# A change to a kernel

A Trainium2 kernel in raw Bass. Each change is traced through the code before it is run; then its result is given, and at the end why.

## The inputs

From the reference program:

~~~python
kernel_name = 'mk_gnn_ffn_d1_gnn_r32_0107b0'
~~~

The reference program's inputs, by name, type and shape:

~~~text
x: float32 [625, 256]
src: int32 [20000]
dst: int32 [20000]
L0_gnn_W0: float32 [512, 256]
L0_gnn_b0: float32 [256]
L0_gnn_W1: float32 [512, 256]
L0_gnn_b1: float32 [256]
L0_gnn_W2: float32 [512, 256]
L0_gnn_b2: float32 [256]
L0_gnn_Wf: float32 [1024, 256]
L0_gnn_bf: float32 [256]
L0_ffn_Wg: float32 [256, 8]
L0_ffn_bg: float32 [8]
L0_ffn_W1: float32 [8, 256, 512]
L0_ffn_b1: float32 [8, 512]
L0_ffn_W2: float32 [8, 512, 256]
L0_ffn_b2: float32 [8, 256]
~~~

## The kernel

This version passes the check below. Parts that the changes do not touch are left out, as marked.

~~~python
import concourse.bass as bass
from concourse import mybir
from contextlib import ExitStack
import numpy as np
NODES = 625
EDGES = 20000
D = 256
LEVELS = 3
EXPERTS = 8
HID = 512
EPS = 1e-5
P = 128
NT = -(-NODES // P)
NPAD = NT * P
LAST = NODES - (NT - 1) * P
KC = D // P
HC = HID // P
EP = 125
ET = EDGES // EP
EH = 2
EQ = ET // EH
assert EP * ET == EDGES and EQ * EH == ET and EQ <= P
CT = 4
CHUNKS = ET // CT
UNROLL = 8
RING = 4
TURNS = CHUNKS // UNROLL
WD = 36
AW = NPAD + WD
MAX_PASSES = -(-NODES // WD)
LOW = 32
BR = LOW + LEVELS + 1
KEY = 1024
assert 2 * CT * EP < 4096
SEGMENTS = [0, 2, 4, TURNS]
SEG_TILES = [[0, 1], [2], [3, 4]]
WARM_DEGREE, WARM_NORM, WARM_GATE, WARM_ROUTE, WARM_GATHER = 10, 12, 4, 10, 24
MAX_TILES = (2 * NODES + EXPERTS * (P - 1)) // P
MIN_PAIRS = -(-2 * NODES // P) // 2
MAX_PAIRS = MAX_TILES // 2
SLOT_TILES = 2 * (MAX_PAIRS + 2)
SPARE = NODES
def build(nc, x, src, dst, W, B, Wf, bf, Wg, bg, W1, b1, W2, b2, out):
    f32, f32r = mybir.dt.float32, mybir.dt.float32r
    bf16, i32, i16, u32 = mybir.dt.bfloat16, mybir.dt.int32, mybir.dt.int16, mybir.dt.uint32
    ALU = mybir.AluOpType
    ACT = mybir.ActivationFunctionType
    AX = mybir.AxisListType
    ds = bass.ds
    ctx = ExitStack()
    with ctx:
        def sb(name, shape, dt, scope=ctx):
            return scope.enter_context(nc.sbuf_tensor(name, shape, dt))
        def sem(name):
            return ctx.enter_context(nc.semaphore(name))
# ... lines 56 to 61 left out
        ident = sb("ident", [P, P], f32)
# ... lines 63 to 66 left out
        mv = sb("mv", [P, NT, 2], f32)
        std = sb("std", [P, NT], f32)
        rstd = sb("rstd", [P, NT], f32)
        var_eps = sb("var_eps", [P, NT], f32)
        newton = sb("newton", [P, NT], f32)
        iota_lo = sb("iota_lo", [P, P, CT], i16)
        gnn = ExitStack()
        w_stage = sb("w_stage", [P, 3, KC, D], f32, gnn)
        w_hi = sb("w_hi", [P, 2, KC, 3 * D], f32r, gnn)
        w_lo = sb("w_lo", [P, 2, KC, 3 * D], f32r, gnn)
        b_rows = sb("b_rows", [BR, D], f32, gnn)
        b_split = sb("b_split", [BR, D], f32r, gnn)
        row_pick = sb("row_pick", [BR, LEVELS + 1, P], f32r, gnn)
# ... lines 80 to 121 left out
        ffn = ExitStack()
        b1_bc = sb("b1_bc", [P, EXPERTS, HID], f32, ffn)
        b2_bc = sb("b2_bc", [P, EXPERTS, D], f32, ffn)
        xc = sb("xc", [P, NT, D], f32, ffn)
# ... lines 126 to 147 left out
        pos_f = sb("pos_f", [P, 2, NT], f32, ffn)
        slot_1 = sb("slot_1", [P, 2, NT], f32, ffn)
        from_tile = sb("from_tile", [P, 2, SLOT_TILES, NT], f32, ffn)
        in_tile = sb("in_tile", [P, 2, SLOT_TILES, NT], f32, ffn)
        hot_pos = sb("hot_pos", [P, SLOT_TILES, NT], f32, ffn)
        tile_start = sb("tile_start", [P, SLOT_TILES, NT], f32, ffn)
        pair_pos = sb("pair_pos", [P, 2, NT], f32, ffn)
        row_id = sb("row_id", [P, NT], f32, ffn)
        hot_place = sb("hot_place", [P, 2, NT, P], f32r, ffn)
        row_in_tile = sb("row_in_tile", [P, 2, SLOT_TILES, NT], f32r, ffn)
        spare_row = sb("spare_row", [P, 1], f32, ffn)
        unused = sb("unused", [P, SLOT_TILES], f32, ffn)
        row_of = sb("row_of", [P, SLOT_TILES], i32, ffn)
        row_now = sb("row_now", [P, 2], i32, ffn)
        iota_s = sb("iota_s", [P, SLOT_TILES], f32, ffn)
        past = sb("past", [1, SLOT_TILES, EXPERTS], f32, ffn)
        owner = sb("owner", [1, SLOT_TILES + 1], f32, ffn)
        owner_i = sb("owner_i", [1, SLOT_TILES + 1], i32, ffn)
        pairs_i = sb("pairs_i", [1, 2], i32, ffn)
        iota_p = sb("iota_p", [P, P], f32, ffn)
        hot_slot = sb("hot_slot", [P, NT, 2 * P], f32r, ffn)
        xt = sb("xt", [P, KC, 2 * P], f32, ffn)
        h_pre = sb("h_pre", [P, HID], f32, ffn)
        h_act = sb("h_act", [P, HID], f32, ffn)
        h_t = sb("h_t", [P, HC, P], f32, ffn)
        warm = sb("warm", [P, NT], f32, ffn)
        y_sb = sb("y_sb", [P, 2, D], f32, ffn)
        ffn.close()
        bank = [ctx.enter_context(nc.psum_tensor(f"bank{i}", [P, 512], f32)) for i in range(2)]
        cnt_ps = ctx.enter_context(nc.psum_tensor("cnt_ps", [P, 1024], f32))
        bank += [cnt_ps[:, 0:512], cnt_ps[:, 512:1024]]
        bank += [ctx.enter_context(nc.psum_tensor("bank4", [P, 512], f32))]
        g_ps = [ctx.enter_context(nc.psum_tensor(f"g_ps{i}", [P, 512], f32)) for i in range(3)]
        def g_tile(t):
            return g_ps[t // 2][:, (t % 2) * D:(t % 2) * D + D]
# ... lines 183 to 240 left out
        x2_lo_done = sem("x2_lo_done")
        xc_t_ps = sem("xc_t_ps")
        xc_t_ready = sem("xc_t_ready")
        score_ps = sem("score_ps")
        both_ready = sem("both_ready")
        prefix_ps = sem("prefix_ps")
        pair_taken = sem("pair_taken")
        hot_ready = sem("hot_ready")
        gathered = sem("gathered")
        xt_ready = sem("xt_ready")
        up_done = sem("up_done")
        pre_ready = sem("pre_ready")
        act_ready = sem("act_ready")
        t_done = sem("t_done")
        h_t_ready = sem("h_t_ready")
        down_done = sem("down_done")
        y_ready = sem("y_ready")
        experts_ready = sem("experts_ready")
        row_pairs_ready = sem("row_pairs_ready")
        row_ps = sem("row_ps")
        rows_ready = sem("rows_ready")
        row_taken = sem("row_taken")
        y_scattered = sem("y_scattered")
        y_landed = sem("y_landed")
        all_scattered = sem("all_scattered")
        pool_turn = sem("pool_turn")
        x1_stored = sem("x1_stored")
        block = ctx.enter_context(nc.Block())
        x_rows = x[0:(NT - 1) * P, :].rearrange("(t p) d -> p t d", p=P)
        HALVES = [(0, 3 * P), (3 * P, NPAD)]
        Z_OUT = [(h, c) for h in range(2) for c in range(KC)]
        Z_ORDER = (2, 3, 0, 1)
        def part(i):
            (h, c) = Z_OUT[i]
            return slice(*HALVES[h]), c
        def z_bank(i):
            return bank[i][:, 0:HALVES[Z_OUT[i][0]][1] - HALVES[Z_OUT[i][0]][0]]
        def rdeg_bank(h):
            return (bank[4][:, 0:HALVES[0][1]], g_ps[2][:, D:2 * D])[h]
        YS_ORDER = (3, 4, 0, 1, 2)
        def ys_bank(l, j):
            return bank[(4, 2, 3)[j % 3] if l == 0 else (4, 0, 1)[j % 3]][:, 0:D]
        DVE_ADDS = [(u, slice(0, NPAD)) for u in range(NT - 2)] + [(NT - 2, slice(0, NPAD // 2))]
        POOL_ADDS = [(NT - 1, slice(0, NPAD)), (NT - 2, slice(NPAD // 2, NPAD))]
        def gather_ps():
            return bank[0].rearrange("p (k s) -> p k s", k=KC)
        def pairs(eng):
            return eng.value_load(pairs_i[0:1, 0:1], min_val=MIN_PAIRS, max_val=MAX_PAIRS)
        def odd_tile(eng):
            return eng.value_load(pairs_i[0:1, 1:2], min_val=0, max_val=1)
        def expert_of(eng, s):
            return eng.value_load(owner_i[0:1, ds(s, 1)], min_val=0, max_val=EXPERTS - 1)
        def pane(c):
            return bank[c % 2][:, 0:NT * WD].rearrange("p (n w) -> p n w", n=NT)
        def pass_end(eng):
            return eng.value_load(meta_i[0:1, 0:1], min_val=2, max_val=MAX_PASSES + 1)
        def general(eng):
            return eng.value_load(meta_i[0:1, 1:2], min_val=0, max_val=1)
        def window_start(eng, c):
            return eng.value_load(base_i[0:1, ds(c, 1)], min_val=0, max_val=NPAD)
        @block.sync
        def _(sp):
            sp.dma_start(dst_nat[:], dst.rearrange("(j q e) -> q j e", j=EH, e=EP)).then_inc(edges_in, 16)
            sp.dma_start(src_nat[:], src.rearrange("(j q e) -> q j e", j=EH, e=EP)).then_inc(edges_in, 16)
            sp.dma_start(dst_chunk[:], dst.rearrange("(c e) -> c e", c=CHUNKS)).then_inc(chunks_in, 16)
            sp.wait_ge(x_zeroed, 1)
            sp.dma_start(x_sb[:, 0:NT - 1, :], x_rows).then_inc(x_in, 16)
            sp.dma_start(x_sb[0:LAST, NT - 1, :], x[(NT - 1) * P:NODES, :]).then_inc(x_in, 16)
            sp.wait_ge(b_zeroed, 1)
            for i, b in enumerate(B + [bf]):
                for row in (i, LOW + i):
                    sp.dma_start(b_rows[row:row + 1, :], b.unsqueeze(0)).then_inc(small_in, 16)
            for l in range(LEVELS + 1):
                if l:
                    sp.wait_ge(w_split, l)
                if l < LEVELS:
                    sp.dma_start(w_stage[:, 0:2, :, :],
                                 W[l].rearrange("(h k p) d -> p h k d", h=2, k=KC)).then_inc(w_in[l], 16)
                sp.dma_start(w_stage[:, 2, :, :],
                             Wf[l * D:(l + 1) * D, :].rearrange("(k p) d -> p k d", k=KC)).then_inc(w_in[l], 16)
            sp.dma_start(wg_sb[:], Wg.rearrange("(k p) e -> p k e", k=KC)).then_inc(ffn_w_in, 16)
            sp.dma_start(bg_bc[:], bg.partition_broadcast(P)).then_inc(ffn_w_in, 16)
            for e in range(EXPERTS):
                sp.dma_start(w1_sb[:, e, :, :], W1[e].rearrange("(k p) h -> p k h", k=KC)).then_inc(ffn_w_in, 16)
                sp.dma_start(w2_sb[:, e, :, :], W2[e].rearrange("(k p) d -> p k d", k=HC)).then_inc(ffn_w_in, 16)
            sp.wait_ge(x1_ready, NT)
            sp.dma_start(out[0:(NT - 1) * P, :].rearrange("(t p) d -> p t d", p=P), x1_sb[:, 0:NT - 1, :])\
                .then_inc(x1_stored, 16)
            sp.dma_start(out[(NT - 1) * P:NODES, :], x1_sb[0:LAST, NT - 1, :]).then_inc(x1_stored, 16)
            sp.dma_start(out[SPARE:, :], x1_sb[:, 0, :]).then_inc(x1_stored, 16)
            for e in range(EXPERTS):
                sp.dma_start(b1_bc[:, e, :], b1[e].partition_broadcast(P)).then_inc(ffn_b_in, 16)
            sp.dma_start(b2_bc[:], b2.rearrange("e d -> (e d)").partition_broadcast(P)
                         .rearrange("p (e d) -> p e d", e=EXPERTS)).then_inc(ffn_b_in, 16)
            sp.wait_ge(all_scattered, 1)
        @block.gpsimd
        def _(pool):
            n = [0]
            def chain(ins):
                n[0] += 1
                ins.then_inc(pool_chain, 1)
                pool.wait_ge(pool_chain, n[0])
# ... lines 343 to 362 left out
            pool.tensor_tensor(row_pick[:], ident[0:BR, 0:LEVELS + 1].unsqueeze(2).broadcast_to((BR, LEVELS + 1, P)),
                               ident[0:BR, LOW:LOW + LEVELS + 1].unsqueeze(2).broadcast_to((BR, LEVELS + 1, P)),
                               ALU.add).then_inc(b_ready, 1)
            pool.wait_ge(small_in, 16 * 2 * (LEVELS + 1))
            chain(pool.tensor_copy(b_split[:], b_rows[:]))
# ... lines 368 to 370 left out
            for l in range(LEVELS):
                pool.tensor_tensor(b_level[:, l, :], b_split[:].bitcast(f32),
                                   row_pick[:, l, 0:1].bitcast(f32).broadcast_to((BR, D)), ALU.mult).then_inc(b_ready, 1)
                pool.wait_ge(b_ready, 3 + l)
            def split_weights(l):
                r = l % 2
                pool.wait_ge(w_in[l], 32 if l < LEVELS else 16)
                if l >= 2:
                    pool.wait_ge(z_done if l - 2 < LEVELS else g_done, 4 * (l - 1))
                parts = [(2, w_stage[:, 2, :, :])]
                if l < LEVELS:
                    chain(pool.tensor_tensor(w_stage[:, 0, :, :], w_stage[:, 0, :, :], w_stage[:, 1, :, :], ALU.subtract))
                    parts = [(0, w_stage[:, 1, :, :]), (1, w_stage[:, 0, :, :]), (2, w_stage[:, 2, :, :])]
                for i, part in parts:
                    pool.tensor_copy(w_hi[:, r, :, i * D:(i + 1) * D], part).then_inc(pool_chain, 1)
                    n[0] += 1
                pool.wait_ge(pool_chain, n[0])
                for i, part in parts:
                    pool.tensor_tensor(w_lo[:, r, :, i * D:(i + 1) * D], part,
                                       w_hi[:, r, :, i * D:(i + 1) * D].bitcast(f32), ALU.subtract)\
                        .then_inc(pool_chain, 1)
                    n[0] += 1
                pool.wait_ge(pool_chain, n[0])
                pool.sem_inc(w_split, 1)
# ... lines 395 to 398 left out
                pool.tensor_tensor(a_hi[:, u, cols], a_hi[:, u, cols].bitcast(f32), a_f[:, u, cols], ALU.add)\
                    .then_inc(a_added_pool, 1)
                pool.wait_ge(a_added_pool, i + 1)
            for l in range(2, LEVELS + 1):
                split_weights(l)
            pool.wait_ge(x1_ready, NT)
            pool.iota(iota_e[:], pattern=[[0, NT], [1, EXPERTS]], base=0, channel_multiplier=0,
                      allow_small_or_imprecise_dtypes=True).then_inc(ffn_consts, 1)
            pool.iota(node_id[:], pattern=[[P, NT]], base=0, channel_multiplier=1,
                      allow_small_or_imprecise_dtypes=True).then_inc(ffn_consts, 1)
            pool.memset(zeros_e[:], 0.0).then_inc(ffn_consts, 1)
            pool.iota(row_id[:], pattern=[[P, NT]], base=1, channel_multiplier=1,
                      allow_small_or_imprecise_dtypes=True).then_inc(ffn_consts, 1)
            pool.iota(iota_s[:], pattern=[[1, SLOT_TILES]], base=0, channel_multiplier=0,
                      allow_small_or_imprecise_dtypes=True).then_inc(ffn_consts, 1)
            pool.iota(iota_p[:], pattern=[[1, P]], base=1, channel_multiplier=0,
                      allow_small_or_imprecise_dtypes=True).then_inc(ffn_consts, 1)
            pool.iota(tile_start[:], pattern=[[P, SLOT_TILES], [0, NT]], base=0, channel_multiplier=0,
                      allow_small_or_imprecise_dtypes=True).then_inc(ffn_consts, 1)
            pool.iota(spare_row[:], pattern=[[0, 1]], base=SPARE + 1, channel_multiplier=1,
                      allow_small_or_imprecise_dtypes=True).then_inc(ffn_consts, 1)
            pool.sem_inc(y_landed, 2)
            pool.wait_ge(x1_stored, 48)
            pool.wait_ge(rows_ready, 1)
            n_pairs = pairs(pool)
            is_odd = odd_tile(pool)
            pool.tensor_copy(row_now[:], row_of[:, 0:2]).then_inc(row_taken, 1)
            pool.wait_ge(row_taken, 1)
            def scatter(s, h):
                pool.wait_ge(y_ready, s + 2)
                pool.sem_inc(pool_turn, 1)
                pool.indirect_dma_start(
                    out=out, out_offset=bass.IndirectOffsetOnAxis(ap=row_now[:, h:h + 1], axis=0),
                    in_=y_sb[:, h, :], in_offset=None, compute_op=ALU.add).then_inc(y_scattered, 16)
                pool.wait_ge(y_scattered, s * 16 + 16)
                pool.sem_inc(y_landed, 1)
            with pool.Fori(0, n_pairs) as p:
                for h in range(2):
                    scatter(p * 2 + h, h)
                pool.tensor_copy(row_now[:], row_of[:, ds(p * 2 + 2, 2)]).then_inc(row_taken, 1)
                pool.wait_ge(row_taken, p + 2)
            with pool.If(is_odd > 0):
                scatter(n_pairs * 2, 0)
            pool.sem_inc(all_scattered, 1)
        @block.scalar
        def _(act):
            act.wait_ge(var_ready, 1)
            act.activation(std[:], var_eps[:], ACT.Sqrt).then_inc(std_ready, 1)
            for i, (h, c) in enumerate(Z_OUT):
                act.wait_ge(xn_t_done, i + 1)
                a, b = HALVES[h]
                act.copy(ht_f[:, c, a:b], bank[i][:, 0:b - a]).then_inc(h0_copied, 1)
                act.copy(ht_hi[:, c, a:b], bank[i][:, 0:b - a]).then_inc(ht_hi_done, 1)
            def ys_upper(l, j):
                t = j if l == 0 else YS_ORDER[j]
                act.wait_ge(ys_done, l * NT + j + 1)
                if l == 0:
                    act.copy(ys_hi[:, t, :], ys_bank(l, j)).then_inc(ys_hi_done, 1)
                else:
                    act.activation(ys_hi[:, t, :], ys_bank(l, j), ACT.Copy, scale=rdeg_col[:, t:t + 1])\
                        .then_inc(ys_hi_done, 1)
            def write_turn(matrices, turn, g, summed, first):
                for c in range(UNROLL):
                    start = window_start(act, g * UNROLL + c)
                    act.wait_ge(a_written, turn * UNROLL + (c + 2))
                    act.wait_ge(summed, first + (c + 1))
                    act.copy(matrices[c % 2][:, :, ds(start, WD)], pane(c)).then_inc(a_written, 1)
            act.wait_ge(a_zeroed, 2)
            act.wait_ge(base_ready, 1)
# ... lines 468 to 484 left out
            act.wait_ge(cnt_read, 1)
            act.copy(cnt_r[:], cnt_f[0:BR, :]).then_inc(cnt_read, 1)
            for i in Z_ORDER:
                cols, c = part(i)
                act.wait_ge(u0_ready, c + 1)
                act.copy(ut_hi[:, c, cols], ht_f[:, c, cols]).then_inc(ut_hi_done, 1)
            for l in range(LEVELS):
                for j, i in enumerate(Z_ORDER):
# ... lines 493 to 505 left out
                for j, i in enumerate(Z_ORDER):
                    cols, c = part(i)
                    act.wait_ge(ht_f_done, 4 * l + j + 1)
                    act.copy(to[:, c, cols], ht_f[:, c, cols]).then_inc(ht_hi_done, 1)
            act.wait_ge(var_ready, 2)
            act.activation(std[:], var_eps[:], ACT.Sqrt).then_inc(std_ready, 1)
            for i in range(NT):
                act.wait_ge(xc_t_ps, i + 1)
                act.copy(xc_t[:, :, i * P:(i + 1) * P],
                         bank[i % 2][:, 0:D].rearrange("p (k s) -> p k s", k=KC)).then_inc(xc_t_ready, 1)
            act.wait_ge(rstd_ready, 2)
            for t in range(NT):
                act.activation(x2_hi[:, t, :], xc[:, t, :], ACT.Copy, scale=rstd[:, t:t + 1]).then_inc(x2_hi_done, 1)
            act.activation(warm[:], std[:], ACT.Gelu)
            def gathered_x(p):
                act.wait_ge(gathered, p + 1)
                act.copy(xt[:], gather_ps()).then_inc(xt_ready, 1)
            def gelu(s):
                act.wait_ge(pre_ready, s + 1)
                act.activation(h_act[:], h_pre[:], ACT.Gelu).then_inc(act_ready, 1)
            def h_transposed(s):
                act.wait_ge(t_done, s + 1)
                act.copy(h_t[:], bank[2].rearrange("p (k s) -> p k s", k=HC)).then_inc(h_t_ready, 1)
            gathered_x(0)
            gelu(0)
            act.wait_ge(experts_ready, 2)
            n_pairs = pairs(act)
            with act.Fori(0, n_pairs) as p:
                h_transposed(p * 2)
                act.wait_ge(up_done, p * 2 + 2)
                gathered_x(p + 1)
                gelu(p * 2 + 1)
                h_transposed(p * 2 + 1)
                gelu(p * 2 + 2)
            with act.If(odd_tile(act) > 0):
                h_transposed(n_pairs * 2)
        @block.vector
        def _(dve):
            n = [0]
            def mark(ins):
                n[0] += 1
                ins.then_inc(vec, 1)
            def wait_marked():
                dve.wait_ge(vec, n[0])
            def chain(ins):
                mark(ins)
                wait_marked()
            def reciprocal_std(round_):
                dve.wait_ge(std_ready, round_)
                chain(dve.reciprocal(rstd[:], std[:]))
                chain(dve.tensor_tensor(newton[:], rstd[:], rstd[:], ALU.mult))
                chain(dve.tensor_tensor(newton[:], newton[:], var_eps[:], ALU.mult))
                chain(dve.tensor_scalar(newton[:], newton[:], -0.5, 1.5, ALU.mult, ALU.add))
                dve.tensor_tensor(rstd[:], rstd[:], newton[:], ALU.mult).then_inc(rstd_ready, 1)
                dve.wait_ge(rstd_ready, round_)
            dve.wait_ge(edges_in, 32)
# ... lines 562 to 581 left out
            def set_windows():
                dve.tensor_tensor(edge_rel[:, 1, :].rearrange("p (c i) -> p c i", i=CT),
                                  edge_key[:].rearrange("p (c i) -> p c i", i=CT),
                                  span_bc[0:EP, 0, :].unsqueeze(2).broadcast_to((EP, CHUNKS, CT)), ALU.subtract)
                dve.tensor_copy(base_i[:], span_bc[0:1, 0, :]).then_inc(base_ready, 1)
# ... lines 587 to 593 left out
            chain(last)
            dve.tensor_scalar(var_eps[:], mv[:, :, 1], EPS, None, ALU.add).then_inc(var_ready, 1)
            reciprocal_std(1)
            for t in range(NT):
                dve.tensor_scalar(xn[:, t, :], x_sb[:, t, :], mv[:, t, 0:1], rstd[:, t:t + 1],
                                  ALU.subtract, ALU.mult).then_inc(xn_ready, 1)
            def ys_lower(l, j):
                t = j if l == 0 else YS_ORDER[j]
                dve.wait_ge(ys_hi_done, l * NT + j + 1)
                if l == 0:
                    dve.tensor_tensor(ys_lo[:, t, :], ys_bank(l, j), ys_hi[:, t, :].bitcast(f32),
                                      ALU.subtract).then_inc(ys_ready, 1)
                else:
                    dve.scalar_tensor_tensor(ys_lo[:, t, :], ys_bank(l, j), rdeg_col[:, t:t + 1],
                                             ys_hi[:, t, :].bitcast(f32), ALU.mult, ALU.subtract)\
                        .then_inc(ys_ready, 1)
# ... lines 610 to 687 left out
            dve.tensor_tensor(diag[:], rdeg_col[:].unsqueeze(2).broadcast_to((P, NT, P)),
                              ident[:].unsqueeze(1).broadcast_to((P, NT, P)), ALU.mult).then_inc(rdeg_ready, 1)
            for l in range(LEVELS):
                if l == 0:
# ... lines 692 to 694 left out
                for j, i in enumerate(Z_ORDER):
# ... lines 696 to 707 left out
                    dve.scalar_tensor_tensor(ht_f[:, c, cols], z_bank(i), 0.0, rdeg[:, cols],
                                             ALU.max, ALU.mult).then_inc(ht_f_done, 1)
                if l < LEVELS - 1:
                    for j in range(NT):
# ... lines 712 to 718 left out
            G_ORDER = (4, 0, 1, 2, 3)
            for t in G_ORDER:
                same_bank = [u for u in range(NT) if u // 2 == t // 2]
                dve.wait_ge(g_done, max(YS_ORDER.index(u) + 1 for u in same_bank))
                dve.tensor_tensor(x1_sb[:, t, :], g_tile(t), x_sb[:, t, :], ALU.add).then_inc(x1_ready, 1)
                n_x1 = G_ORDER.index(t) + 1
                if n_x1 in (1, 3, NT):
# ... lines 726 to 731 left out
            chain(last)
            dve.tensor_scalar(var_eps[:], mv[:, :, 1], EPS, None, ALU.add).then_inc(var_ready, 1)
            for t in range(NT):
                dve.tensor_scalar(xc[:, t, :], x1_sb[:, t, :], mv[:, t, 0:1], None, ALU.subtract).then_inc(xc_ready, 1)
            reciprocal_std(2)
            dve.wait_ge(xc_ready, NT)
# ... lines 738 to 741 left out
            for t in range(NT):
                dve.wait_ge(x2_hi_done, t + 1)
                dve.scalar_tensor_tensor(x2_lo[:, t, :], xc[:, t, :], rstd[:, t:t + 1], x2_hi[:, t, :].bitcast(f32),
                                         ALU.mult, ALU.subtract).then_inc(x2_lo_done, 1)
            dve.wait_ge(score_ps, 1)
            tokens = (P, NT, EXPERTS)
# ... lines 748 to 795 left out
            mark(dve.scalar_tensor_tensor(in_tile[:], from_tile[:], float(P), from_tile[:], ALU.is_le, ALU.mult))
            dve.tensor_copy(owner_i[:], owner[:])
            wait_marked()
            mark(dve.tensor_tensor(hot_pos[:], in_tile[:, 0], in_tile[:, 1], ALU.max))
            dve.tensor_scalar(pos_f[:], pos_i[:], 1.0, None, ALU.add)
            wait_marked()
            def take_pair(p):
                dve.tensor_copy(pair_pos[:], hot_pos[:, ds(p * 2, 2), :]).then_inc(pair_taken, 1)
            def one_hot(p, place):
                for h in range(2):
                    last = dve.tensor_tensor(hot_slot[:, :, h * P:(h + 1) * P],
                                             iota_p[:].unsqueeze(1).broadcast_to((P, NT, P)),
                                             place[:, h, :].unsqueeze(2).broadcast_to((P, NT, P)), ALU.is_equal)
                last.then_inc(hot_ready, 1)
                dve.wait_ge(hot_ready, p + 1)
            def add_b1(s, e):
                dve.wait_ge(up_done, s + 1)
                dve.wait_ge(act_ready, s)
                dve.tensor_tensor(h_pre[:], bank[1][:, :], b1_bc[:, ds(e, 1), :], ALU.add).then_inc(pre_ready, 1)
            def add_b2(s, h, e):
                dve.wait_ge(y_landed, s + 1)
                dve.wait_ge(down_done, s + 1)
                dve.tensor_tensor(y_sb[:, h, :], bank[3][:, 0:D], b2_bc[:, ds(e, 1), :], ALU.add).then_inc(y_ready, 1)
            one_hot(0, hot_pos[:, 0:2, :])
            dve.tensor_single_scalar(pairs_i[:, 0:1], owner_i[:, SLOT_TILES:], 1, ALU.arith_shift_right)\
                .then_inc(experts_ready, 1)
            dve.tensor_single_scalar(pairs_i[:, 1:2], owner_i[:, SLOT_TILES:], 1, ALU.bitwise_and)\
                .then_inc(experts_ready, 1)
            dve.tensor_tensor(hot_place[:].rearrange("p k t m -> p (k t) m"),
                              iota_p[:].unsqueeze(1).broadcast_to((P, 2 * NT, P)),
                              pos_f[:].rearrange("p k t -> p (k t)").unsqueeze(2).broadcast_to((P, 2 * NT, P)),
                              ALU.is_equal)
            def row_of_tile(k):
                return dve.scalar_tensor_tensor(row_in_tile[:, k], in_tile[:, k], 0.0,
                                                row_id[:].unsqueeze(1).broadcast_to((P, SLOT_TILES, NT)),
                                                ALU.is_gt, ALU.mult)
            row_of_tile(0)
            row_of_tile(1).then_inc(row_pairs_ready, 1)
            dve.wait_ge(gathered, 1)
            one_hot(1, hot_pos[:, 2:4, :])
            dve.wait_ge(experts_ready, 2)
            dve.wait_ge(ffn_b_in, 16 * (EXPERTS + 1))
            e = expert_of(dve, 0)
            dve.wait_ge(up_done, 1)
            dve.tensor_tensor(h_pre[:], bank[1][:, :], b1_bc[:, ds(e, 1), :], ALU.add).then_inc(pre_ready, 1)
            dve.wait_ge(row_ps, 1)
            rows_1 = bank[4][:, 0:SLOT_TILES]
            chain(dve.tensor_scalar(unused[:], rows_1, 0.0, spare_row[:], ALU.is_equal, ALU.mult))
            dve.scalar_tensor_tensor(row_of[:], rows_1, -1.0, unused[:], ALU.add, ALU.add).then_inc(rows_ready, 1)
            dve.sem_inc(y_ready, 1)
            n_pairs = pairs(dve)
            with dve.Fori(0, n_pairs) as p:
                a, b = p * 2, p * 2 + 1
                e_b = expert_of(dve, b)
                e_a = expert_of(dve, a)
                add_b1(b, e_b)
                take_pair(p + 2)
                dve.wait_ge(gathered, p + 2)
                dve.wait_ge(pair_taken, p + 1)
                one_hot(p + 2, pair_pos)
                add_b2(a, 0, e_a)
                add_b1(b + 1, expert_of(dve, b + 1))
                add_b2(b, 1, e_b)
            with dve.If(odd_tile(dve) > 0):
                s = n_pairs * 2
                add_b2(s, 0, expert_of(dve, s))
        @block.tensor
        def _(pe):
            def exact3(out_, lhs, rhs, first, last):
                (lh, ll), (rh, rl) = lhs, rhs
                pe.matmul(out_, lh, rh, start=first, stop=False, skip_group_check=True)
                pe.matmul(out_, lh, rl, start=False, stop=False, skip_group_check=True)
                return pe.matmul(out_, ll, rh, start=False, stop=last, skip_group_check=True)
            def keep_busy(n, free=3):
                for _ in range(n):
                    pe.matmul(bank[free][:, 0:P], ident[:], ident[:], start=True, stop=True)
# ... lines 872 to 893 left out
            def ys_product(l, j):
                t = j if l == 0 else YS_ORDER[j]
                r, cols, o = l % 2, slice(t * P, (t + 1) * P), ys_bank(l, j)
                (hi, lo) = (ht_hi, ht_lo) if l == 0 else (ut_hi, ut_lo)
                for k in range(KC):
                    last = exact3(o, (hi[:, k, cols], lo[:, k, cols]),
                                  (w_hi[:, r, k, 0:D], w_lo[:, r, k, 0:D]), k == 0, k == KC - 1)
                last.then_inc(ys_done, 1)
            def g_product(l, t, hi=ht_hi, lo=ht_lo):
                r, cols = l % 2, slice(t * P, (t + 1) * P)
                for k in range(KC):
                    last = exact3(g_tile(t), (hi[:, k, cols], lo[:, k, cols]),
                                  (w_hi[:, r, k, 2 * D:], w_lo[:, r, k, 2 * D:]), False,
                                  l == LEVELS and k == KC - 1)
                return last
            pe.wait_ge(b_ready, 2)
            for t in range(NT):
                pe.matmul(g_tile(t), row_pick[:, LEVELS, :], b_split[:], start=t % 2 == 0, stop=False,
                          skip_group_check=True)
            def sum_turn(turn, g, add_to=None):
                for c in range(UNROLL):
                    if add_to is not None:
# ... lines 916 to 956 left out
            def degrees(ones, a_t):
                for u in range(NT):
                    pe.wait_ge(a_added, min(u + 1, NT - 1))
                    if u >= NT - 2:
                        pe.wait_ge(a_added_pool, 2)
                    for cols in parts:
                        last = pe.matmul(cnt_ps[:, cols], ones, a_t[:, u, cols], start=u == 0, stop=u == NT - 1,
                                         skip_group_check=True)
                last.then_inc(cnt_done, 1)
# ... lines 966 to 969 left out
            def gathered_sum(l, i, y_parts, a_t, first, last):
                cols, c = part(i)
                m = slice(c * P, (c + 1) * P)
                for u in range(NT):
                    for y in y_parts:
                        step = pe.matmul(z_bank(i), y[:, u, m], a_t[:, u, cols],
                                         start=first and u == 0 and y is y_parts[0],
                                         stop=last and u == NT - 1 and y is y_parts[-1], skip_group_check=True)
                if last:
                    step.then_inc(z_done, 1)
            def own_part(l, i, bias, cnt, first, last):
                cols, c = part(i)
                m = slice(c * P, (c + 1) * P)
                pe.matmul(z_bank(i), bias[:, l, m], cnt[:, cols], start=first, stop=False, skip_group_check=True)
                for k in range(KC):
                    step = exact3(z_bank(i), (w_hi[:, l % 2, k, D + c * P:D + (c + 1) * P],
                                              w_lo[:, l % 2, k, D + c * P:D + (c + 1) * P]),
                                  (ut_hi[:, k, cols], ut_lo[:, k, cols]), False, last and k == KC - 1)
                if last and c == KC - 1:
                    step.then_inc(z_done, KC)
            def add_h(l):
                pe.wait_ge(ht_ready, 4 * (l + 1))
                for t in range(NT):
                    step = g_product(l, t)
                step.then_inc(g_added, 1)
# ... lines 995 to 1073 left out
                pe.matmul(before[:, j * EXPERTS:], ones_bf[:], both_bf[:, 0:NT - j, :].rearrange("p t e -> p (t e)"),
                          start=False, stop=j == NT - 1, skip_group_check=True)
            for t in range(NT):
                last = pe.matmul(total, ones_bf[:], both_bf[:, t, :], start=False, stop=t == NT - 1,
                                 skip_group_check=True)
            last.then_inc(prefix_ps, 1)
            def gather(p):
                pe.wait_ge(hot_ready, p + 1)
                for k in range(KC):
                    o = bank[0][:, k * 2 * P:(k + 1) * 2 * P]
                    for t in range(NT):
                        pe.matmul(o, x2_hi[:, t, k * P:(k + 1) * P], hot_slot[:, t, :], start=t == 0 and k == 0,
                                  stop=False, skip_group_check=True)
                        last = pe.matmul(o, x2_lo[:, t, k * P:(k + 1) * P], hot_slot[:, t, :], start=False,
                                         stop=t == NT - 1, skip_group_check=True)
                last.then_inc(gathered, 1)
            def up(h, e):
                for k in range(KC):
                    last = pe.matmul(bank[1][:, :], xt[:, k, h * P:(h + 1) * P], w1_sb[:, ds(e, 1), k, :],
                                     start=k == 0, stop=k == KC - 1)
                last.then_inc(up_done, 1)
            def transpose_h(s):
                pe.wait_ge(act_ready, s + 1)
                for k in range(HC):
                    last = pe.transpose(bank[2][:, k * P:(k + 1) * P], h_act[:, k * P:(k + 1) * P], ident[:])
                last.then_inc(t_done, 1)
            def down(s, e):
                pe.wait_ge(y_ready, s + 1)
                pe.wait_ge(h_t_ready, s + 1)
                for k in range(HC):
                    last = pe.matmul(bank[3][:, 0:D], h_t[:, k, :], w2_sb[:, ds(e, 1), k, :], start=k == 0,
                                     stop=k == HC - 1)
                last.then_inc(down_done, 1)
            keep_busy(WARM_GATHER)
            pe.wait_ge(x2_lo_done, NT)
            gather(0)
            pe.wait_ge(row_pairs_ready, 1)
            for k in range(2):
                for t in range(NT):
                    last = pe.matmul(bank[4][:, 0:SLOT_TILES], hot_place[:, k, t, :], row_in_tile[:, k, :, t],
                                     start=k == 0 and t == 0, stop=k == 1 and t == NT - 1)
            last.then_inc(row_ps, 1)
            pe.wait_ge(experts_ready, 2)
            e = expert_of(pe, 0)
            pe.wait_ge(xt_ready, 1)
            up(0, e)
            n_pairs = pairs(pe)
            with pe.Fori(0, n_pairs) as p:
                a, b = p * 2, p * 2 + 1
                gather(p + 1)
                e_a = expert_of(pe, a)
                transpose_h(a)
                e_b = expert_of(pe, b)
                up(1, e_b)
                e_next = expert_of(pe, b + 1)
                down(a, e_a)
                transpose_h(b)
                pe.wait_ge(xt_ready, p + 2)
                up(0, e_next)
                down(b, e_b)
            with pe.If(odd_tile(pe) > 0):
                s = n_pairs * 2
                transpose_h(s)
                down(s, expert_of(pe, s))
_INS = ["x", "src", "dst"] + [f"L0_gnn_{n}" for n in ("W0", "b0", "W1", "b1", "W2", "b2", "Wf", "bf")] \
    + [f"L0_ffn_{n}" for n in ("Wg", "bg", "W1", "b1", "W2", "b2")]
def kernel(**inputs):
# ... lines 1141 to 1144 left out
    for name in _INS:
        a = np.ascontiguousarray(inputs[name])
        arrays[f"in_{name}"] = a
        ap[name] = nc.dram_tensor(f"in_{name}", a.shape, mybir.dt.from_np(a.dtype), kind="ExternalInput").ap()
    out = nc.dram_tensor("out_rows", (SPARE + P, D), mybir.dt.float32, kind="ExternalOutput").ap()
# ... lines 1150 to 1156 left out
~~~

## The check

Each version is built for the chip and then run in the instruction-level simulator with its race detector on. The run must end, and the outputs must be finite and agree with the reference within bounds. A version can fail by a data race, a semaphore race, a deadlock, NaN or inf, wrong values, a read of memory that it has not written, or a refusal by the build. The simulator fills memory that was never written with NaN and refuses most reads of bytes that still belong to an earlier tile. The race detector takes semaphore waits and drains, with what follows from them, as order. Queue order serves between TensorE's matmuls and transposes, except in the row-tile case below; on another engine it does not order a compute instruction's write after an earlier compute instruction's read, whatever the distance. It also counts as data races, when nothing orders them, two engines on one PSUM bank and 32-partition quadrant, reads included; two matmuls from different row tiles of one tiling mode into one bank and quadrant; and two Pool instructions in which different Q7 cores both read or both write the same 16 partitions, the cores being counted from each operand's start partition. A wait on an engine's compute instruction covers its earlier compute instructions. Most reads of SBUF or PSUM bytes last written under another tensor's name are refused, padding included.

## Change 1, to the kernel above

~~~diff
--- before.py
+++ after.py
@@ -40,6 +40,8 @@
 MAX_PAIRS = MAX_TILES // 2
 SLOT_TILES = 2 * (MAX_PAIRS + 2)
 SPARE = NODES
+SCRATCH = NPAD + P
+assert SPARE + P <= SCRATCH
 def build(nc, x, src, dst, W, B, Wf, bf, Wg, bg, W1, b1, W2, b2, out):
     f32, f32r = mybir.dt.float32, mybir.dt.float32r
     bf16, i32, i16, u32 = mybir.dt.bfloat16, mybir.dt.int32, mybir.dt.int16, mybir.dt.uint32
@@ -70,6 +72,8 @@
         var_eps = sb("var_eps", [P, NT], f32)
         newton = sb("newton", [P, NT], f32)
         iota_lo = sb("iota_lo", [P, P, CT], i16)
+        x2_rows = nc.dram_tensor("x2_rows", (SCRATCH, D), f32, kind="Internal").ap()
+        y_odd = nc.dram_tensor("y_odd", (SCRATCH, D), f32, kind="Internal").ap()
         gnn = ExitStack()
         w_stage = sb("w_stage", [P, 3, KC, D], f32, gnn)
         w_hi = sb("w_hi", [P, 2, KC, 3 * D], f32r, gnn)
@@ -151,14 +155,12 @@
         in_tile = sb("in_tile", [P, 2, SLOT_TILES, NT], f32, ffn)
         hot_pos = sb("hot_pos", [P, SLOT_TILES, NT], f32, ffn)
         tile_start = sb("tile_start", [P, SLOT_TILES, NT], f32, ffn)
-        pair_pos = sb("pair_pos", [P, 2, NT], f32, ffn)
         row_id = sb("row_id", [P, NT], f32, ffn)
         hot_place = sb("hot_place", [P, 2, NT, P], f32r, ffn)
         row_in_tile = sb("row_in_tile", [P, 2, SLOT_TILES, NT], f32r, ffn)
         spare_row = sb("spare_row", [P, 1], f32, ffn)
         unused = sb("unused", [P, SLOT_TILES], f32, ffn)
         row_of = sb("row_of", [P, SLOT_TILES], i32, ffn)
-        row_now = sb("row_now", [P, 2], i32, ffn)
         iota_s = sb("iota_s", [P, SLOT_TILES], f32, ffn)
         past = sb("past", [1, SLOT_TILES, EXPERTS], f32, ffn)
         owner = sb("owner", [1, SLOT_TILES + 1], f32, ffn)
@@ -166,6 +168,10 @@
         pairs_i = sb("pairs_i", [1, 2], i32, ffn)
         iota_p = sb("iota_p", [P, P], f32, ffn)
         hot_slot = sb("hot_slot", [P, NT, 2 * P], f32r, ffn)
+        x2_f = sb("x2_f", [P, NT, D], f32, ffn)
+        xg = sb("xg", [P, 2, D], f32, ffn)
+        row_put = sb("row_put", [P, 2], i32, ffn)
+        row_get = sb("row_get", [P, 2], i32, ffn)
         xt = sb("xt", [P, KC, 2 * P], f32, ffn)
         h_pre = sb("h_pre", [P, HID], f32, ffn)
         h_act = sb("h_act", [P, HID], f32, ffn)
@@ -244,9 +250,18 @@
         score_ps = sem("score_ps")
         both_ready = sem("both_ready")
         prefix_ps = sem("prefix_ps")
-        pair_taken = sem("pair_taken")
         hot_ready = sem("hot_ready")
         gathered = sem("gathered")
+        odd_zeroed = sem("odd_zeroed")
+        zeros_ready = sem("zeros_ready")
+        x2_f_done = sem("x2_f_done")
+        x2_stored = sem("x2_stored")
+        get_taken = sem("get_taken")
+        put_taken = sem("put_taken")
+        x_gathered = [sem(f"x_gathered{h}") for h in range(2)]
+        x_t_done = sem("x_t_done")
+        scattered = [sem(f"scattered{h}") for h in range(2)]
+        odd_added = sem("odd_added")
         xt_ready = sem("xt_ready")
         up_done = sem("up_done")
         pre_ready = sem("pre_ready")
@@ -259,9 +274,6 @@
         row_pairs_ready = sem("row_pairs_ready")
         row_ps = sem("row_ps")
         rows_ready = sem("rows_ready")
-        row_taken = sem("row_taken")
-        y_scattered = sem("y_scattered")
-        y_landed = sem("y_landed")
         all_scattered = sem("all_scattered")
         pool_turn = sem("pool_turn")
         x1_stored = sem("x1_stored")
@@ -328,6 +340,9 @@
                 .then_inc(x1_stored, 16)
             sp.dma_start(out[(NT - 1) * P:NODES, :], x1_sb[0:LAST, NT - 1, :]).then_inc(x1_stored, 16)
             sp.dma_start(out[SPARE:, :], x1_sb[:, 0, :]).then_inc(x1_stored, 16)
+            sp.wait_ge(zeros_ready, 1)
+            sp.dma_start(y_odd.rearrange("(p r) d -> p r d", p=P),
+                         xg[:, 0:1, :].broadcast_to((P, SCRATCH // P, D))).then_inc(odd_zeroed, 16)
             for e in range(EXPERTS):
                 sp.dma_start(b1_bc[:, e, :], b1[e].partition_broadcast(P)).then_inc(ffn_b_in, 16)
             sp.dma_start(b2_bc[:], b2.rearrange("e d -> (e d)").partition_broadcast(P)
@@ -402,6 +417,7 @@
             for l in range(2, LEVELS + 1):
                 split_weights(l)
             pool.wait_ge(x1_ready, NT)
+            pool.memset(xg[:], 0.0).then_inc(zeros_ready, 1)
             pool.iota(iota_e[:], pattern=[[0, NT], [1, EXPERTS]], base=0, channel_multiplier=0,
                       allow_small_or_imprecise_dtypes=True).then_inc(ffn_consts, 1)
             pool.iota(node_id[:], pattern=[[P, NT]], base=0, channel_multiplier=1,
@@ -417,28 +433,55 @@
                       allow_small_or_imprecise_dtypes=True).then_inc(ffn_consts, 1)
             pool.iota(spare_row[:], pattern=[[0, 1]], base=SPARE + 1, channel_multiplier=1,
                       allow_small_or_imprecise_dtypes=True).then_inc(ffn_consts, 1)
-            pool.sem_inc(y_landed, 2)
+            pool.wait_ge(rows_ready, 1)
+            pool.tensor_copy(row_get[:], row_of[:, 2:4]).then_inc(get_taken, 1)
+            pool.wait_ge(x2_stored, 32)
+            pool.wait_ge(odd_zeroed, 16)
+            pool.wait_ge(get_taken, 1)
+            def gather(h):
+                pool.sem_inc(pool_turn, 1)
+                pool.indirect_dma_start(
+                    out=xg[:, h, :], out_offset=None, in_=x2_rows,
+                    in_offset=bass.IndirectOffsetOnAxis(ap=row_get[:, h:h + 1], axis=0)).then_inc(x_gathered[h], 16)
+            for h in range(2):
+                gather(h)
             pool.wait_ge(x1_stored, 48)
-            pool.wait_ge(rows_ready, 1)
+            for h in range(2):
+                pool.sem_inc(scattered[h], 16)
             n_pairs = pairs(pool)
             is_odd = odd_tile(pool)
-            pool.tensor_copy(row_now[:], row_of[:, 0:2]).then_inc(row_taken, 1)
-            pool.wait_ge(row_taken, 1)
-            def scatter(s, h):
+            def scatter(p, h):
+                s = p * 2 + h
+                pool.wait_ge(scattered[h], p * 16 + 16)
+                pool.tensor_copy(row_put[:, h:h + 1], row_of[:, ds(s, 1)]).then_inc(put_taken, 1)
+                pool.wait_ge(put_taken, s + 1)
                 pool.wait_ge(y_ready, s + 2)
                 pool.sem_inc(pool_turn, 1)
                 pool.indirect_dma_start(
-                    out=out, out_offset=bass.IndirectOffsetOnAxis(ap=row_now[:, h:h + 1], axis=0),
-                    in_=y_sb[:, h, :], in_offset=None, compute_op=ALU.add).then_inc(y_scattered, 16)
-                pool.wait_ge(y_scattered, s * 16 + 16)
-                pool.sem_inc(y_landed, 1)
+                    out=(out, y_odd)[h], out_offset=bass.IndirectOffsetOnAxis(ap=row_put[:, h:h + 1], axis=0),
+                    in_=y_sb[:, h, :], in_offset=None, compute_op=ALU.add).then_inc(scattered[h], 16)
             with pool.Fori(0, n_pairs) as p:
+                scatter(p, 0)
                 for h in range(2):
-                    scatter(p * 2 + h, h)
-                pool.tensor_copy(row_now[:], row_of[:, ds(p * 2 + 2, 2)]).then_inc(row_taken, 1)
-                pool.wait_ge(row_taken, p + 2)
+                    pool.wait_ge(x_gathered[h], p * 16 + 16)
+                pool.tensor_copy(row_get[:], row_of[:, ds(p * 2 + 4, 2)]).then_inc(get_taken, 1)
+                pool.wait_ge(get_taken, p + 2)
+                pool.wait_ge(x_t_done, p * 2 + 1)
+                gather(0)
+                scatter(p, 1)
+                pool.wait_ge(x_t_done, p * 2 + 2)
+                gather(1)
             with pool.If(is_odd > 0):
-                scatter(n_pairs * 2, 0)
+                scatter(n_pairs, 0)
+                pool.wait_ge(scattered[0], n_pairs * 16 + 32)
+            pool.wait_ge(scattered[0], n_pairs * 16 + 16)
+            pool.wait_ge(scattered[1], n_pairs * 16 + 16)
+            for h in range(2):
+                pool.wait_ge(x_gathered[h], n_pairs * 16 + 16)
+            pool.sem_inc(pool_turn, 1)
+            pool.dma_start(out[0:NPAD, :], y_odd[0:NPAD, :], accum_op=ALU.add, max_dma_last_dim=4096)\
+                .then_inc(odd_added, 16)
+            pool.wait_ge(odd_added, 16)
             pool.sem_inc(all_scattered, 1)
         @block.scalar
         def _(act):
@@ -516,27 +559,33 @@
             act.wait_ge(rstd_ready, 2)
             for t in range(NT):
                 act.activation(x2_hi[:, t, :], xc[:, t, :], ACT.Copy, scale=rstd[:, t:t + 1]).then_inc(x2_hi_done, 1)
+            for t in range(NT):
+                act.activation(x2_f[:, t, :], xc[:, t, :], ACT.Copy, scale=rstd[:, t:t + 1]).then_inc(x2_f_done, 1)
+            act.wait_ge(x2_f_done, NT)
+            act.dma_start(x2_rows[0:NPAD, :].rearrange("(t p) d -> p t d", p=P), x2_f[:]).then_inc(x2_stored, 16)
+            act.dma_start(x2_rows[NPAD:, :], x2_f[:, 0, :]).then_inc(x2_stored, 16)
             act.activation(warm[:], std[:], ACT.Gelu)
-            def gathered_x(p):
-                act.wait_ge(gathered, p + 1)
-                act.copy(xt[:], gather_ps()).then_inc(xt_ready, 1)
+            def x_transposed(s, h):
+                act.wait_ge(x_t_done, s - 1)
+                act.copy(xt[:, :, h * P:(h + 1) * P], bank[0][:, 0:D].rearrange("p (k s) -> p k s", k=KC))\
+                    .then_inc(xt_ready, 1)
             def gelu(s):
                 act.wait_ge(pre_ready, s + 1)
                 act.activation(h_act[:], h_pre[:], ACT.Gelu).then_inc(act_ready, 1)
             def h_transposed(s):
                 act.wait_ge(t_done, s + 1)
                 act.copy(h_t[:], bank[2].rearrange("p (k s) -> p k s", k=HC)).then_inc(h_t_ready, 1)
-            gathered_x(0)
+            act.wait_ge(gathered, 1)
+            act.copy(xt[:], gather_ps()).then_inc(xt_ready, 2)
             gelu(0)
             act.wait_ge(experts_ready, 2)
             n_pairs = pairs(act)
             with act.Fori(0, n_pairs) as p:
-                h_transposed(p * 2)
-                act.wait_ge(up_done, p * 2 + 2)
-                gathered_x(p + 1)
-                gelu(p * 2 + 1)
-                h_transposed(p * 2 + 1)
-                gelu(p * 2 + 2)
+                for h in range(2):
+                    s = p * 2 + h
+                    h_transposed(s)
+                    x_transposed(s + 2, h)
+                    gelu(s + 1)
             with act.If(odd_tile(act) > 0):
                 h_transposed(n_pairs * 2)
         @block.vector
@@ -799,24 +848,20 @@
             mark(dve.tensor_tensor(hot_pos[:], in_tile[:, 0], in_tile[:, 1], ALU.max))
             dve.tensor_scalar(pos_f[:], pos_i[:], 1.0, None, ALU.add)
             wait_marked()
-            def take_pair(p):
-                dve.tensor_copy(pair_pos[:], hot_pos[:, ds(p * 2, 2), :]).then_inc(pair_taken, 1)
-            def one_hot(p, place):
+            def one_hot(place):
                 for h in range(2):
                     last = dve.tensor_tensor(hot_slot[:, :, h * P:(h + 1) * P],
                                              iota_p[:].unsqueeze(1).broadcast_to((P, NT, P)),
                                              place[:, h, :].unsqueeze(2).broadcast_to((P, NT, P)), ALU.is_equal)
                 last.then_inc(hot_ready, 1)
-                dve.wait_ge(hot_ready, p + 1)
             def add_b1(s, e):
                 dve.wait_ge(up_done, s + 1)
                 dve.wait_ge(act_ready, s)
                 dve.tensor_tensor(h_pre[:], bank[1][:, :], b1_bc[:, ds(e, 1), :], ALU.add).then_inc(pre_ready, 1)
             def add_b2(s, h, e):
-                dve.wait_ge(y_landed, s + 1)
                 dve.wait_ge(down_done, s + 1)
                 dve.tensor_tensor(y_sb[:, h, :], bank[3][:, 0:D], b2_bc[:, ds(e, 1), :], ALU.add).then_inc(y_ready, 1)
-            one_hot(0, hot_pos[:, 0:2, :])
+            one_hot(hot_pos[:, 0:2, :])
             dve.tensor_single_scalar(pairs_i[:, 0:1], owner_i[:, SLOT_TILES:], 1, ALU.arith_shift_right)\
                 .then_inc(experts_ready, 1)
             dve.tensor_single_scalar(pairs_i[:, 1:2], owner_i[:, SLOT_TILES:], 1, ALU.bitwise_and)\
@@ -831,17 +876,15 @@
                                                 ALU.is_gt, ALU.mult)
             row_of_tile(0)
             row_of_tile(1).then_inc(row_pairs_ready, 1)
-            dve.wait_ge(gathered, 1)
-            one_hot(1, hot_pos[:, 2:4, :])
+            dve.wait_ge(row_ps, 1)
+            rows_1 = bank[4][:, 0:SLOT_TILES]
+            chain(dve.tensor_scalar(unused[:], rows_1, 0.0, spare_row[:], ALU.is_equal, ALU.mult))
+            dve.scalar_tensor_tensor(row_of[:], rows_1, -1.0, unused[:], ALU.add, ALU.add).then_inc(rows_ready, 1)
             dve.wait_ge(experts_ready, 2)
             dve.wait_ge(ffn_b_in, 16 * (EXPERTS + 1))
             e = expert_of(dve, 0)
             dve.wait_ge(up_done, 1)
             dve.tensor_tensor(h_pre[:], bank[1][:, :], b1_bc[:, ds(e, 1), :], ALU.add).then_inc(pre_ready, 1)
-            dve.wait_ge(row_ps, 1)
-            rows_1 = bank[4][:, 0:SLOT_TILES]
-            chain(dve.tensor_scalar(unused[:], rows_1, 0.0, spare_row[:], ALU.is_equal, ALU.mult))
-            dve.scalar_tensor_tensor(row_of[:], rows_1, -1.0, unused[:], ALU.add, ALU.add).then_inc(rows_ready, 1)
             dve.sem_inc(y_ready, 1)
             n_pairs = pairs(dve)
             with dve.Fori(0, n_pairs) as p:
@@ -849,15 +892,14 @@
                 e_b = expert_of(dve, b)
                 e_a = expert_of(dve, a)
                 add_b1(b, e_b)
-                take_pair(p + 2)
-                dve.wait_ge(gathered, p + 2)
-                dve.wait_ge(pair_taken, p + 1)
-                one_hot(p + 2, pair_pos)
+                dve.wait_ge(scattered[0], p * 16 + 16)
                 add_b2(a, 0, e_a)
                 add_b1(b + 1, expert_of(dve, b + 1))
+                dve.wait_ge(scattered[1], p * 16 + 16)
                 add_b2(b, 1, e_b)
             with dve.If(odd_tile(dve) > 0):
                 s = n_pairs * 2
+                dve.wait_ge(scattered[0], n_pairs * 16 + 16)
                 add_b2(s, 0, expert_of(dve, s))
         @block.tensor
         def _(pe):
@@ -1077,8 +1119,8 @@
                 last = pe.matmul(total, ones_bf[:], both_bf[:, t, :], start=False, stop=t == NT - 1,
                                  skip_group_check=True)
             last.then_inc(prefix_ps, 1)
-            def gather(p):
-                pe.wait_ge(hot_ready, p + 1)
+            def gather():
+                pe.wait_ge(hot_ready, 1)
                 for k in range(KC):
                     o = bank[0][:, k * 2 * P:(k + 1) * 2 * P]
                     for t in range(NT):
@@ -1092,6 +1134,11 @@
                     last = pe.matmul(bank[1][:, :], xt[:, k, h * P:(h + 1) * P], w1_sb[:, ds(e, 1), k, :],
                                      start=k == 0, stop=k == KC - 1)
                 last.then_inc(up_done, 1)
+            def transpose_x(p, h):
+                pe.wait_ge(x_gathered[h], p * 16 + 16)
+                for k in range(KC):
+                    last = pe.transpose(bank[0][:, k * P:(k + 1) * P], xg[:, h, k * P:(k + 1) * P], ident[:])
+                last.then_inc(x_t_done, 1)
             def transpose_h(s):
                 pe.wait_ge(act_ready, s + 1)
                 for k in range(HC):
@@ -1106,7 +1153,7 @@
                 last.then_inc(down_done, 1)
             keep_busy(WARM_GATHER)
             pe.wait_ge(x2_lo_done, NT)
-            gather(0)
+            gather()
             pe.wait_ge(row_pairs_ready, 1)
             for k in range(2):
                 for t in range(NT):
@@ -1120,16 +1167,18 @@
             n_pairs = pairs(pe)
             with pe.Fori(0, n_pairs) as p:
                 a, b = p * 2, p * 2 + 1
-                gather(p + 1)
                 e_a = expert_of(pe, a)
+                e_b = expert_of(pe, b)
                 transpose_h(a)
-                e_b = expert_of(pe, b)
+                pe.wait_ge(xt_ready, b + 1)
                 up(1, e_b)
+                transpose_x(p, 0)
                 e_next = expert_of(pe, b + 1)
                 down(a, e_a)
                 transpose_h(b)
-                pe.wait_ge(xt_ready, p + 2)
+                pe.wait_ge(xt_ready, b + 2)
                 up(0, e_next)
+                transpose_x(p, 1)
                 down(b, e_b)
             with pe.If(odd_tile(pe) > 0):
                 s = n_pairs * 2
~~~

### Trace

1. Hunks in order.
   - Constants: `SCRATCH = NPAD + P` = 768; the assert needs 625 + 128 = 753 <= 768.
   - DRAM: `x2_rows` and `y_odd`, each (768, 256) f32, Internal.
   - SBUF: `pair_pos` and `row_now` go. `x2_f`, `xg`, `row_put` and `row_get` arrive in the `ffn` scope.
   - Semaphores: `pair_taken`, `row_taken`, `y_scattered` and `y_landed` go. `scattered[h]`, `x_gathered[h]`, `x_t_done`, `x2_stored`, `odd_zeroed` and others arrive.
   - SP: one DMA zeroes `y_odd` from `xg`.
   - Pool: memsets `xg`, gathers rows by index, scatters even tiles to `out` and odd tiles to `y_odd`, then adds `y_odd` into `out`.
   - ACT: writes `x2_f`, stores it twice, copies half of `xt` per tile.
   - DVE: one `one_hot` only; `row_of` is made earlier; `add_b2` waits on `scattered`.
   - PE: `gather()` runs once; `transpose_x` writes `bank[0]`.

2. Sizes. MAX_TILES = (1250 + 889)//128 = 16, MAX_PAIRS = 8, SLOT_TILES = 20. `row_of[:, ds(p * 2 + 4, 2)]` at p = 7 is columns 18 and 19, in bounds. SBUF growth is 5120 + 2048 + 16 - 48 = about 7 KiB in a scope that reuses `gnn` space; the total cannot be formed from the printed lines.

3. Who writes the DRAM scratch? `x2_rows[0:NPAD, :]` takes all of `x2_f`, and `x2_rows[NPAD:, :]` takes 128 rows, exactly 640 to 767. `y_odd.rearrange("(p r) d -> p r d", p=P)` with `SCRATCH // P` = 6 covers 768 rows. The largest index is -1 + 626 + 127 = 752. Pool waits `x2_stored` 32 and `odd_zeroed` 16, both full counts, before any gather or scatter. No unwritten row can be reached.

4. Is `xg` safe as the zero source? Pool memsets it after `x1_ready` reaches NT, and `zeros_ready` releases SP. The first gather into `xg` waits `odd_zeroed` 16, so SP's read is over. For memory reused from `gnn`, `x1_ready` NT follows all of `g_done`, hence the PE reads, and Pool's own weight work is waited on by `pool_chain`. The same wait admits the neighbouring iotas into this scope. Which old tensor lies beneath is in left-out lines.

5. DVE reorder. `row_of` now follows `row_ps` 1. PE reaches `row_ps` after `gather()` (needs `hot_ready` 1, set by the single `one_hot`) and `row_pairs_ready`, set just before. Neither needs a later DVE instruction, so no cycle. `chain` orders `unused` before `row_of`. Pool copies columns 2:4 after `rows_ready` and waits `get_taken` 1 before the DMA reads them.

6. Loop, p = 0. `xt_ready` is 2 after the first full copy. PE: `transpose_h(0)` on `act_ready` 1; the wait `b + 1` = 2 is met; `up(1)`; `transpose_x(0, 0)` on `x_gathered[0]` 16 gives `x_t_done` 1. ACT: `h_transposed(0)`, then `x_transposed(2, 0)` with wait 2 - 1 = 1, giving `xt_ready` 3, then `gelu(1)` on DVE's `add_b1(1)`. PE: `down(0)`, `transpose_h(1)`, wait `b + 2` = 3, `up(0)`, `transpose_x(0, 1)` gives 2, `down(1)`. ACT's `x_transposed(3, 1)` waits 2 and raises `xt_ready` to 4.
   At p = 1, b = 3, PE waits 4 and then 5; p = 7 gives b = 15 and waits 16 and 17, against 2 + 14 = 16 already, then one more. Counts agree.

7. Can `xt` be overwritten under `up`? Half 0 is rewritten after `x_t_done` from `transpose_x(p, 0)`, issued on PE after the `up(0)` that read it. Half 1 is rewritten after `transpose_x(p, 1)`, later than `up(1)`. The Trainium skill states that matmuls complete in program order, so the increment covers those reads.

8. PSUM. `bank[0]`: `transpose_x(0, 0)` follows `xt_ready` 2, so ACT has read the gather; `transpose_x(0, 1)` follows 3; `transpose_x(1, 0)` follows 4. `bank[1]`: `up(1)` follows `act_ready` a + 1, which follows `pre_ready`, so DVE has read it. `bank[2]`: `down(a)` waits `h_t_ready` before `transpose_h(b)`. `bank[3]`: `down(s)` waits `y_ready` s + 1, one start credit plus s adds. DVE's read of `bank[4]` meets no later writer. The f32 transpose into an f32 bank with f32 `ident` has legal operands.

9. Pool index buffers. At p, `row_get` is rewritten after `x_gathered[0]` and `[1]` reach p*16 + 16: one initial gather plus p earlier trips, so both readers are done. `xg` half 0 is refilled after `x_t_done` 2p + 1, half 1 after 2p + 2. `row_put` column h is rewritten after `scattered[h]` p*16 + 16; `put_taken` then equals s + 1. Every copy starts at partition 0, so each Q7 core keeps its own partitions.

10. `scattered[h]`: could two DMAs share a count? A 16 credit is given once, and each scatter waits p*16 + 16 before issuing, so one is in flight per semaphore. DVE at p = 0 passes on the credit; at p = 1 it needs 32, the landed scatter that read `y_sb` half h. Mid trip p = 4 needs 80 = 16 + 4*16. One unease: the Trainium skill advises that a DMA semaphore be dedicated and 0 at first DMA use, and this one starts at 16. The order of credit and DMA is still fixed by Pool's own wait, so no wait has two possible sources; whether a check objects is open.

11. Accumulates. The skill warns that accumulating DMAs on the same bytes lose writes. Even scatters hit `out` one at a time after `x1_stored` 48, odd ones hit `y_odd` one at a time, and the two streams touch different tensors. The final add waits both at n*16 + 16, and n*16 + 32 in the odd branch. Spare rows are distinct per partition.

12. Does any wait circle? Pool's `gather(0)` at p needs `x_t_done` 2p + 1, which needs the previous gather only. `scatter(p, 1)` needs `y_ready` 2p + 3, from `down(b)`, which needs `transpose_x(p, 1)` on an already issued gather. Next trip's `transpose_x` needs gathers that follow these scatters. DVE's `scattered[1]` wait at p needs scatter p - 1. It advances. The last trip leaves one unused gather per half, waited at n*16 + 16.

13. Final DMA: `out[0:NPAD, :]` is 640 of 753 rows, fp32 to fp32 with add, from Pool, the engine that the skill requires for accumulate. `max_dma_last_dim=4096` has no stated unit; the skill gives 2048 elements as the collective unit's maximum, so a refusal cannot be excluded, but nothing printed shows one.

14. Values: `x2_f` is xc*rstd in fp32, what `x2_hi + x2_lo` carried; later pairs get it by gather and transpose. The result is x1 + even tiles + odd tiles, only reordered. Padding rows go to spare rows.

15. Weighing: no fault is established. The riskiest new access is the refill of `xg` under PE's transposes, closed by `pool.wait_ge(x_t_done, p * 2 + 1)` and its partner. The remaining doubt is build acceptance of the final add and the pre-credited semaphore. The forecast is a pass.

Verdict before the run: it passes the check (chance of passing: 77 in 100).

### Result

The version failed with a data race.

~~~text
RaceCondition: Single-core race (core 0)
READ(pos_f) without proper synchronization with prior op WRITE(pos_f) which is DVE instruction #227, but this READ is only synchronized with DVE instructions through #226.
Prior Instruction I-1830 : DVE TensorScalarPtr out=[dt.float32@pos_f_set:[[10, 128], [1, 10]]] in=[dt.int32@pos_i_set:[[10, 128], [1, 10]], 1] op0=AluOpType.add reverse0=False op1=AluOpType.bypass reverse1=False apply_transpose=False is_tensor_scalar_addr=False is_scalar_tensor_tensor=False is_tensor_tensor_scan=False negate_second_output=False 
Current Instruction I-1836 : DVE TensorTensor out=[dt.float32r@hot_place_set:[[1280, 128], [1, 1280]]] in=[dt.float32@iota_p_set:[[128, 128], [0, 10], [1, 128]], dt.float32@pos_f_set:[[10, 128], [1, 10], [0, 128]]] op=AluOpType.is_equal 
~~~

## Trying a fix

The message names DVE instruction #227, `dve.tensor_scalar(pos_f[:], pos_i[:], ...)`, as the unsynchronized write and the `hot_place` comparison as its reader, ordered only through #226. The `pos_f` write is not marked; the `wait_marked()` after it counts only the preceding `mark(...)` of `hot_pos`, which fits #226. Before the change, `one_hot(0, ...)` followed, and its `dve.wait_ge(hot_ready, p + 1)` covered all earlier DVE instructions, `pos_f` included. The change deleted that line, and neither `pairs_i` instruction is waited on before `hot_place`. A repair can put a DVE wait on the `pos_f` write or a later DVE compute instruction, or an explicit drain, ahead of the reader. Restoring the wait in `one_hot`, now called once with count 1, gives back the whole former order. The other printed users of `hot_pos`, `owner_i`, `in_tile` and `pairs_i` have waits.

~~~diff
--- before.py
+++ after.py
@@ -855,4 +855,5 @@
                                              place[:, h, :].unsqueeze(2).broadcast_to((P, NT, P)), ALU.is_equal)
                 last.then_inc(hot_ready, 1)
+                dve.wait_ge(hot_ready, 1)
             def add_b1(s, e):
                 dve.wait_ge(up_done, s + 1)
~~~

The last `one_hot` instruction follows the `pos_f` write on DVE, so waiting for its single increment of `hot_ready` covers that write before `hot_place` reads it. The wait needs nothing from another engine, so it adds no cycle, and no space or count changes. What remains is a second fault hidden by the first: the pre-credited `scattered` semaphores, reused memory under `xg`, or the final accumulating DMA. The recount of the loop found none, so a pass is expected. Chance of passing: 80 in 100.

The patched version stopped with an error in the simulator.

~~~text
RuntimeError: Attempt to update semaphore #178 scattered0 in software dma but it must start at 0 and instead its value is 16
~~~

### A second try, on top of the first

The `pos_f` race is gone from the message; another fault that it hid now shows. The simulator refuses a software DMA update of semaphore #178, `scattered0`, because it starts at 16, not 0. `pool.sem_inc(scattered[h], 16)` gives that credit before the first scatter, the doubt that step 10 of the trace left open. The repair must let the DMA start from 0 and keep every wait's meaning. Dropping the credit for both halves and lowering each wait by 16 does so: before tile p of a half, exactly p scatters must have landed. This touches the Pool wait in `scatter`, the three closing Pool waits and three DVE waits. The other DMA semaphores that arrive with the change, `x_gathered`, `odd_zeroed`, `x2_stored` and `odd_added`, have no credit.

~~~diff
--- before.py
+++ after.py
@@ -447,11 +447,9 @@
                 gather(h)
             pool.wait_ge(x1_stored, 48)
-            for h in range(2):
-                pool.sem_inc(scattered[h], 16)
             n_pairs = pairs(pool)
             is_odd = odd_tile(pool)
             def scatter(p, h):
                 s = p * 2 + h
-                pool.wait_ge(scattered[h], p * 16 + 16)
+                pool.wait_ge(scattered[h], p * 16)
                 pool.tensor_copy(row_put[:, h:h + 1], row_of[:, ds(s, 1)]).then_inc(put_taken, 1)
                 pool.wait_ge(put_taken, s + 1)
@@ -474,7 +472,7 @@
             with pool.If(is_odd > 0):
                 scatter(n_pairs, 0)
-                pool.wait_ge(scattered[0], n_pairs * 16 + 32)
-            pool.wait_ge(scattered[0], n_pairs * 16 + 16)
-            pool.wait_ge(scattered[1], n_pairs * 16 + 16)
+                pool.wait_ge(scattered[0], n_pairs * 16 + 16)
+            pool.wait_ge(scattered[0], n_pairs * 16)
+            pool.wait_ge(scattered[1], n_pairs * 16)
             for h in range(2):
                 pool.wait_ge(x_gathered[h], n_pairs * 16 + 16)
@@ -894,12 +892,12 @@
                 e_a = expert_of(dve, a)
                 add_b1(b, e_b)
-                dve.wait_ge(scattered[0], p * 16 + 16)
+                dve.wait_ge(scattered[0], p * 16)
                 add_b2(a, 0, e_a)
                 add_b1(b + 1, expert_of(dve, b + 1))
-                dve.wait_ge(scattered[1], p * 16 + 16)
+                dve.wait_ge(scattered[1], p * 16)
                 add_b2(b, 1, e_b)
             with dve.If(odd_tile(dve) > 0):
                 s = n_pairs * 2
-                dve.wait_ge(scattered[0], n_pairs * 16 + 16)
+                dve.wait_ge(scattered[0], n_pairs * 16)
                 add_b2(s, 0, expert_of(dve, s))
         @block.tensor
~~~

Each `scattered` semaphore is now raised by its scatters alone and starts at 0. At p = 0 the waits ask for 0 and pass; afterwards they ask for every earlier scatter of that half, and the next one follows `y_ready`, raised after DVE's wait. DVE no longer waits for Pool before its first `y_sb` write; the waits behind `x1_ready` should cover reused memory there. The final accumulating DMA has not yet been reached and remains the larger risk, but a pass is more likely. Chance of passing: 77 in 100.

The patched version passed the check.

The run confirms both repairs together in the simulator; the patched version was not run on a chip, and the wait in `one_hot` was never passed alone. The patch cures both faults. The wait in `one_hot` also holds back the `pairs_i` writes, which do not need it; it could stand just before `hot_place`. "DVE no longer waits for Pool before its first `y_sb` write" is false: `down_done` 1 follows `transpose_x(0, 0)`, which waits for Pool's `x_gathered[0]`. Which old tensor lies under `y_sb` is in left-out lines, so that part rests on the run.

## Why change 1 failed

The rule that decides the first fault is the check's own: on the DVE, a read needs a completion wait or an explicit drain that reaches the write, and a wait on an engine's compute instruction covers its earlier compute instructions. In the passing kernel the wait at the end of `one_hot` gave `pos_f` that cover. The Trainium skill on VectorE says that the drain does not make a same-engine read-after-write safe, but that one intervening DVE op removed the stale reads measured. Four stand between here (two one-hot comparisons, two `pairs_i` writes), so a chip would likely read correct bytes (not run).

The second fault has its own rule: a semaphore that a software DMA raises must be 0 at its first DMA use. The Trainium skill on DMA states it, and the simulator enforced it. Before the change, the start credit went to `y_landed`, which only `sem_inc` raised, while the DMAs raised `y_scattered` from 0. The change merged credit and DMA count into `scattered[h]`.

The trace in hindsight. Step 5 left the gap. It said that `hot_ready` 1 is "set by the single `one_hot`" and checked the PE's use of it and the chain around `unused`. It never listed what the removed line `dve.wait_ge(hot_ready, p + 1)` had been ordering on the DVE. Step 1 also omitted that removal. By contrast `owner_i` is written before the marked `hot_pos`, so its reads by `pairs_i` stay covered.

Step 10 found the second fault, the credit of 16, and quoted the rule that decides it, but left the outcome open, and step 15 still forecast a pass. Its reasoning about who may raise the count was sound and beside the point: the start value alone was refused. The doubt in step 13 about the final add is cleared for the build and the simulator, since the patched version passed with that DMA unchanged.

Step 2 also miscounted: EXPERTS * (P - 1) is 8 * 127 = 1016, so MAX_TILES is 2266 // 128 = 17, not 16. MAX_PAIRS stays 8 and SLOT_TILES 20. Step 12's "needs the previous gather only" is too narrow: on the PE, `transpose_x(p, 0)` also stands behind the `act_ready` and `xt_ready` waits, though these too are met by earlier work.

To carry over. When a change deletes a same-engine semaphore wait on an engine other than TensorE, list every earlier instruction on that engine that the wait covered, and find another wait or an explicit drain before each later access that conflicts with one of them. When it merges two semaphores, check that none that a software DMA raises carries a start credit.
